# Per-tile gram set sizes with a finer split for the last tile, and a separate row-shaped final layer and store for the last tile with a new batch-to-tile mapping

A Trainium2 kernel in raw Bass, reviewed for correctness before it was run.

## The reference

~~~python
import numpy as np
import jax
import jax.numpy as jnp
def _softmax(x, axis=-1):
    return jax.nn.softmax(x, axis=axis)
def _gelu(x):
    return jax.nn.gelu(x, approximate=True)
def _silu(x):
    return jax.nn.silu(x)
def _sigmoid(x):
    return jax.nn.sigmoid(x)
def _layernorm(x, axis=-1, eps=1e-05):
    m = jnp.mean(x, axis=axis, keepdims=True)
    v = jnp.var(x, axis=axis, keepdims=True)
    return (x - m) / jnp.sqrt(v + eps)
def _scatter_add(tgt, idx, src, axis=0):
    return tgt.at[idx].add(src)
def _segment_sum(src, seg, n):
    return jax.ops.segment_sum(src, seg, n)
kernel_name = 'mk_dlrm_tower_d1_rec_r8_db43e5'
def setup_inputs(seed: int=0):
    np.random.seed(seed)
    _w = jnp.asarray
    def _rec_inputs():
        import jax
        import jax.numpy as jnp
        _tk = jax.random.key(seed)
        ids = jnp.stack([jax.random.randint(jax.random.fold_in(_tk, 200 + f), (512,), 0, v, jnp.int32) for f, v in enumerate([1000, 1250, 1250, 12500, 1000, 1250, 12500, 1000, 125000, 1250, 1250, 1000, 1000, 1000, 1250, 1000, 12500, 1000, 12500, 12500, 1250, 1250, 12500, 1000, 1250, 12500])], axis=1)
        tbl_0 = 0.05 * jax.random.normal(jax.random.fold_in(_tk, 500 + 0), (1000, 128), jnp.float32)
        tbl_1 = 0.05 * jax.random.normal(jax.random.fold_in(_tk, 500 + 1), (1250, 128), jnp.float32)
        tbl_2 = 0.05 * jax.random.normal(jax.random.fold_in(_tk, 500 + 2), (1250, 128), jnp.float32)
        tbl_3 = 0.05 * jax.random.normal(jax.random.fold_in(_tk, 500 + 3), (12500, 128), jnp.float32)
        tbl_4 = 0.05 * jax.random.normal(jax.random.fold_in(_tk, 500 + 4), (1000, 128), jnp.float32)
        tbl_5 = 0.05 * jax.random.normal(jax.random.fold_in(_tk, 500 + 5), (1250, 128), jnp.float32)
        tbl_6 = 0.05 * jax.random.normal(jax.random.fold_in(_tk, 500 + 6), (12500, 128), jnp.float32)
        tbl_7 = 0.05 * jax.random.normal(jax.random.fold_in(_tk, 500 + 7), (1000, 128), jnp.float32)
        tbl_8 = 0.05 * jax.random.normal(jax.random.fold_in(_tk, 500 + 8), (125000, 128), jnp.float32)
        tbl_9 = 0.05 * jax.random.normal(jax.random.fold_in(_tk, 500 + 9), (1250, 128), jnp.float32)
        tbl_10 = 0.05 * jax.random.normal(jax.random.fold_in(_tk, 500 + 10), (1250, 128), jnp.float32)
        tbl_11 = 0.05 * jax.random.normal(jax.random.fold_in(_tk, 500 + 11), (1000, 128), jnp.float32)
        tbl_12 = 0.05 * jax.random.normal(jax.random.fold_in(_tk, 500 + 12), (1000, 128), jnp.float32)
        tbl_13 = 0.05 * jax.random.normal(jax.random.fold_in(_tk, 500 + 13), (1000, 128), jnp.float32)
        tbl_14 = 0.05 * jax.random.normal(jax.random.fold_in(_tk, 500 + 14), (1250, 128), jnp.float32)
        tbl_15 = 0.05 * jax.random.normal(jax.random.fold_in(_tk, 500 + 15), (1000, 128), jnp.float32)
        tbl_16 = 0.05 * jax.random.normal(jax.random.fold_in(_tk, 500 + 16), (12500, 128), jnp.float32)
        tbl_17 = 0.05 * jax.random.normal(jax.random.fold_in(_tk, 500 + 17), (1000, 128), jnp.float32)
        tbl_18 = 0.05 * jax.random.normal(jax.random.fold_in(_tk, 500 + 18), (12500, 128), jnp.float32)
        tbl_19 = 0.05 * jax.random.normal(jax.random.fold_in(_tk, 500 + 19), (12500, 128), jnp.float32)
        tbl_20 = 0.05 * jax.random.normal(jax.random.fold_in(_tk, 500 + 20), (1250, 128), jnp.float32)
        tbl_21 = 0.05 * jax.random.normal(jax.random.fold_in(_tk, 500 + 21), (1250, 128), jnp.float32)
        tbl_22 = 0.05 * jax.random.normal(jax.random.fold_in(_tk, 500 + 22), (12500, 128), jnp.float32)
        tbl_23 = 0.05 * jax.random.normal(jax.random.fold_in(_tk, 500 + 23), (1000, 128), jnp.float32)
        tbl_24 = 0.05 * jax.random.normal(jax.random.fold_in(_tk, 500 + 24), (1250, 128), jnp.float32)
        tbl_25 = 0.05 * jax.random.normal(jax.random.fold_in(_tk, 500 + 25), (12500, 128), jnp.float32)
        _rk = jax.random.fold_in(_tk, 7)
        r_dense_x = -0.000514642 + 1.00011 * jax.random.normal(jax.random.fold_in(_rk, 101), (512, 128), jnp.float32)
        W_top1 = 0.0456912 * jax.random.normal(jax.random.fold_in(_tk, 801), (479, 512), jnp.float32)
        W_top2 = 0.0441942 * jax.random.normal(jax.random.fold_in(_tk, 802), (512, 256), jnp.float32)
        W_top3 = 0.0625 * jax.random.normal(jax.random.fold_in(_tk, 803), (256, 1), jnp.float32)
        b_top1 = jnp.zeros((512,), jnp.float32)
        b_top2 = jnp.zeros((256,), jnp.float32)
        return (r_dense_x, ids, tbl_0, tbl_1, tbl_2, tbl_3, tbl_4, tbl_5, tbl_6, tbl_7, tbl_8, tbl_9, tbl_10, tbl_11, tbl_12, tbl_13, tbl_14, tbl_15, tbl_16, tbl_17, tbl_18, tbl_19, tbl_20, tbl_21, tbl_22, tbl_23, tbl_24, tbl_25, W_top1, b_top1, W_top2, b_top2, W_top3)
    r_dense_x, ids, tbl_0, tbl_1, tbl_2, tbl_3, tbl_4, tbl_5, tbl_6, tbl_7, tbl_8, tbl_9, tbl_10, tbl_11, tbl_12, tbl_13, tbl_14, tbl_15, tbl_16, tbl_17, tbl_18, tbl_19, tbl_20, tbl_21, tbl_22, tbl_23, tbl_24, tbl_25, W_top1, b_top1, W_top2, b_top2, W_top3 = _rec_inputs()
    def _L0_rec_setup():
        import jax, jax.numpy as jnp
        import numpy as np
        F = 26
        D = 128
        B = 2048
        _TRIU_I, _TRIU_J = np.triu_indices(F + 1, k=1)
        _TRIU_I = jnp.asarray(_TRIU_I)
        _TRIU_J = jnp.asarray(_TRIU_J)
        key = jax.random.key(seed)
        k1, k2 = jax.random.split(key)
        sparse_x = jax.random.normal(k1, (B, F, D), dtype=jnp.float32)
        dense_x = jax.random.normal(k2, (B, D), dtype=jnp.float32)
        return {'sparse_x': sparse_x, 'dense_x': dense_x}
    _L0_rec_all = _L0_rec_setup()
    _L0_rec_in = {k: v for k, v in _L0_rec_all.items() if k in ()}
    del _L0_rec_all
    return {'r_dense_x': r_dense_x, 'ids': ids, 'tbl_0': tbl_0, 'tbl_1': tbl_1, 'tbl_2': tbl_2, 'tbl_3': tbl_3, 'tbl_4': tbl_4, 'tbl_5': tbl_5, 'tbl_6': tbl_6, 'tbl_7': tbl_7, 'tbl_8': tbl_8, 'tbl_9': tbl_9, 'tbl_10': tbl_10, 'tbl_11': tbl_11, 'tbl_12': tbl_12, 'tbl_13': tbl_13, 'tbl_14': tbl_14, 'tbl_15': tbl_15, 'tbl_16': tbl_16, 'tbl_17': tbl_17, 'tbl_18': tbl_18, 'tbl_19': tbl_19, 'tbl_20': tbl_20, 'tbl_21': tbl_21, 'tbl_22': tbl_22, 'tbl_23': tbl_23, 'tbl_24': tbl_24, 'tbl_25': tbl_25, 'W_top1': W_top1, 'b_top1': b_top1, 'W_top2': W_top2, 'b_top2': b_top2, 'W_top3': W_top3}
def reference(r_dense_x, ids, tbl_0, tbl_1, tbl_2, tbl_3, tbl_4, tbl_5, tbl_6, tbl_7, tbl_8, tbl_9, tbl_10, tbl_11, tbl_12, tbl_13, tbl_14, tbl_15, tbl_16, tbl_17, tbl_18, tbl_19, tbl_20, tbl_21, tbl_22, tbl_23, tbl_24, tbl_25, W_top1, b_top1, W_top2, b_top2, W_top3):
    import jax
    import jax.numpy as jnp
    def _L0_rec_ref(sparse_x, dense_x):
        import jax, jax.numpy as jnp
        import numpy as np
        F = 26
        D = 128
        B = 2048
        _TRIU_I, _TRIU_J = np.triu_indices(F + 1, k=1)
        _TRIU_I = jnp.asarray(_TRIU_I)
        _TRIU_J = jnp.asarray(_TRIU_J)
        combined = jnp.concatenate([sparse_x, dense_x[:, None, :]], axis=1)
        interact = jnp.einsum('bfd,bgd->bfg', combined, combined)
        return interact[:, _TRIU_I, _TRIU_J]
    e = jnp.stack([tbl_0[ids[:, 0]], tbl_1[ids[:, 1]], tbl_2[ids[:, 2]], tbl_3[ids[:, 3]], tbl_4[ids[:, 4]], tbl_5[ids[:, 5]], tbl_6[ids[:, 6]], tbl_7[ids[:, 7]], tbl_8[ids[:, 8]], tbl_9[ids[:, 9]], tbl_10[ids[:, 10]], tbl_11[ids[:, 11]], tbl_12[ids[:, 12]], tbl_13[ids[:, 13]], tbl_14[ids[:, 14]], tbl_15[ids[:, 15]], tbl_16[ids[:, 16]], tbl_17[ids[:, 17]], tbl_18[ids[:, 18]], tbl_19[ids[:, 19]], tbl_20[ids[:, 20]], tbl_21[ids[:, 21]], tbl_22[ids[:, 22]], tbl_23[ids[:, 23]], tbl_24[ids[:, 24]], tbl_25[ids[:, 25]]], axis=1)
    z = _L0_rec_ref(e, r_dense_x)
    z = z.reshape(z.shape[0], -1)
    h = jnp.concatenate([z, r_dense_x], axis=1)
    h = jnp.maximum(h @ W_top1 + b_top1, 0.0)
    h = jnp.maximum(h @ W_top2 + b_top2, 0.0)
    y = h @ W_top3
    return y
_drawn_inputs = setup_inputs
def setup_inputs(seed=0):
    import zlib
    import numpy as np
    out = dict(_drawn_inputs(seed))
    spreads = {'b_top1': (0.0, 0.1), 'b_top2': (0.0, 0.1)}
    factors = {}
    for name, (base, spread) in spreads.items():
        noise = np.random.default_rng([zlib.crc32(name.encode()), seed]).standard_normal(out[name].shape)
        drawn = base * np.exp(spread * noise) if base else spread * noise
        out[name] = jnp.asarray(drawn.astype(out[name].dtype))
    for name, factor in factors.items():
        out[name] = (out[name] * factor).astype(out[name].dtype)
    return out
~~~

## The kernel before

This version passed the check below.

~~~python
from contextlib import ExitStack
import numpy as np
import concourse.bass as bass
from concourse import mybir
P = 128
B = 512
D = 128
N_FIELDS = 26
N_SLOTS = 27
N1, N2 = 512, 256
TILES = B // P
Q = 4
G = P // Q
PAD = 32
ONEHOT = [0, 4, 7, 11, 12, 13, 15, 17, 23, 1]
FIELD_ROWS = [1000] * 9 + [1250]
CHUNKS = [-(-n // P) for n in FIELD_ROWS]
MAX_CHUNKS = max(CHUNKS)
GATHERED = [f for f in range(N_FIELDS) if f not in ONEHOT]
NG = len(GATHERED)
NO = len(ONEHOT)
SLOT_FIELD = [N_FIELDS] + GATHERED + ONEHOT
BANKS = [range(n, n + 4) for n in range(1, NG + 1, 4)]
LAST_BANKS = BANKS[:-1] + [range(NG - 3, NG), range(NG, NG + 1)]
BANK_SLOTS = [BANKS] * (TILES - 1) + [LAST_BANKS]
TR_BEFORE = [sum(len(banks) for banks in BANK_SLOTS[:t]) for t in range(TILES + 1)]
TR_OUT = [[sum((len(banks) + 1 - p) // 2 for banks in BANK_SLOTS[:t]) for t in range(TILES + 1)] for p in (0, 1)]
DVE_CHUNKS = {8: ((0, 1), (2,), (3, 4)), 10: ((0, 1, 2), (3,), (4, 5))}
SHARED_COLS = {8: 192, 10: 368}
DVE_PARTS = 4
SPREAD_AT = (0, 32)
SPREAD_ROWS = SPREAD_AT[1] + NO
WARM_UP = (4, 10)
WEIGHTS_AFTER = 3
TABLES = 2
WEIGHTS = 6 * 16
REST = 4
NJ = N_SLOTS - 1
SET_G = 8
HALF = Q // 2
SETS = G // SET_G
GRAM_BANKS = 3
RECTS = [(1, 2)] + [(j, 3) for j in range(3, N_SLOTS, 3)]
NC = 3
def shared(o):
    return sum(len(cs) for cs in DVE_CHUNKS[CHUNKS[o]])
def act_cols(o):
    return (CHUNKS[o] - shared(o)) * B - SHARED_COLS[CHUNKS[o]]
def rest_pieces(o):
    at = [CHUNKS[o] * r // REST for r in range(REST + 1)]
    return [slice(at[r], at[r + 1]) for r in range(REST)]
def rect_at(r):
    return sum(nj * (j0 + nj - 1) for j0, nj in RECTS[:r])
N_PACKED = rect_at(len(RECTS))
assert N_PACKED <= NC * P
ACT_RECTS_EARLY = [8, 7, 6]
ACT_RECTS_LATE = [5, 4]
LAST_CHUNKS = (2, 1, 0)
assert rect_at(7) <= 2 * P and rect_at(5) <= P and rect_at(6) >= P
EARLY_J = RECTS[6][0] - 1
ALU = mybir.AluOpType
ACT = mybir.ActivationFunctionType
F32 = mybir.dt.float32
F16 = mybir.dt.float16
F32R = mybir.dt.float32r
BF16 = mybir.dt.bfloat16
I32 = mybir.dt.int32
def tower(nc, dense, ids, ids_by_field, tables, w1_pairs, w1_dense, b1, w2, b2, w3, out):
    with ExitStack() as ctx:
        def sb(name, shape, dt=F32):
            return ctx.enter_context(nc.sbuf_tensor(name, shape, dt))
        def psum(name, shape):
            return ctx.enter_context(nc.psum_tensor(name, shape, F32))
        def sem(name):
            return ctx.enter_context(nc.semaphore(name))
        ids_sb = sb("ids_sb", [P, TILES, N_FIELDS], I32)
        dense_sb = sb("dense_sb", [P, TILES, D])
        rows = sb("rows", [P, TILES, NG, D])
        xt = sb("xt", [P, TILES, P, PAD])
        dense_t = sb("dense_t", [P, TILES, P])
        gram_sb = sb("gram_sb", [P, NJ, G])
        pairs = sb("pairs", [P, NJ, PAD])
        packed = sb("packed", [P, NC * P])
        pairs_t = sb("pairs_t", [P, NC, P])
        h1 = sb("h1", [P, N1 // P, P])
        h2 = sb("h2", [P, N2 // P, P])
        y_sb = sb("y_sb", [P, TILES])
        w1p_sb = sb("w1p_sb", [P, NC, N1])
        w1d_sb = sb("w1d_sb", [P, N1])
        w2_sb = sb("w2_sb", [P, N1 // P, N2])
        w3_sb = sb("w3_sb", [P, N2 // P])
        b1_sb = sb("b1_sb", [P, N1 // P])
        b2_sb = sb("b2_sb", [P, N2 // P])
        ident = sb("ident", [P, P])
        zeros = sb("zeros", [P, B], BF16)
        row_of = sb("row_of", [P, MAX_CHUNKS], I32)
        field_of = sb("field_of", [P, NO], I32)
        row_f = sb("row_f", [P, MAX_CHUNKS])
        row_neg = sb("row_neg", [P, MAX_CHUNKS])
        field_ids = sb("field_ids", [NO, B], I32)
        field_ids16 = sb("field_ids16", [P, B], F16)
        ids_again = sb("ids_again", [SPREAD_ROWS, B], F16)
        select = sb("select", [P, NO, P], F16)
        select_again = sb("select_again", [SPREAD_ROWS, NO, P], F16)
        onehot = sb("onehot", [P, 2, MAX_CHUNKS, B], F32R)
        table = sb("table", [P, TABLES, MAX_CHUNKS, D])
        high = sb("high", [P, 2, MAX_CHUNKS, D], F32R)
        low = sb("low", [P, 2, MAX_CHUNKS, D], F32R)
        tr_ps = [psum(f"tr_ps{i}", [P, 4, P]) for i in range(2)]
        gram_ps = [psum(f"gram_ps{i}", [P, 512]) for i in range(GRAM_BANKS)]
        act_ps = psum("act_ps", [P, 512])
        dve_ps = psum("dve_ps", [P, 512])
        top_ps = psum("top_ps", [P, 4, P])
        pick_ps = gram_ps[1:]
        ids_ps_dve = [dve_ps, gram_ps[0]]
        ids_ps_act = [act_ps[:], top_ps[:].rearrange("p c n -> p (c n)")]
        h1_ps = [act_ps[:, 0:P], act_ps[:, P:2 * P], dve_ps[:, 0:P], dve_ps[:, P:2 * P]]
        h1_ps_last = [act_ps[:, 0:P], tr_ps[1][:, 0, :], dve_ps[:, 0:P], tr_ps[0][:, 0, :]]
        back_ps_last = [gram_ps[2][:, 0:P], gram_ps[1][:, 0:P], gram_ps[0][:, 0:P]]
        h2_ps = [top_ps[:, 0, :], top_ps[:, 1, :]]
        h2_ps_last = [act_ps[:, 0:P], dve_ps[:, 0:P]]
        y_ps = top_ps[:, 2, 0:1]
        ids_in = sem("ids_in")
        dense_in = sem("dense_in")
        weights_in = sem("weights_in")
        field_ids_in = sem("field_ids_in")
        table_in = [sem(f"table_in{i}") for i in range(TABLES)]
        gathered = [[sem(f"gathered{t}_{n}") for n in range(len(BANK_SLOTS[t]))] for t in range(TILES)]
        zeros_ready = sem("zeros_ready")
        ident_zero = sem("ident_zero")
        ident_ready = sem("ident_ready")
        row_ready = sem("row_ready")
        pad_zero = sem("pad_zero")
        row_f_ready = sem("row_f_ready")
        row_neg_ready = sem("row_neg_ready")
        select_ready = sem("select_ready")
        ids16_zero = sem("ids16_zero")
        ids16_ready = sem("ids16_ready")
        spread_again = sem("spread_again")
        ids_spread = sem("ids_spread")
        distance_ready = sem("distance_ready")
        high_ready = sem("high_ready")
        onehot_dve = sem("onehot_dve")
        onehot_act = sem("onehot_act")
        low_ready = sem("low_ready")
        pick_done = sem("pick_done")
        pick_out = sem("pick_out")
        dense_ready = sem("dense_ready")
        dense_out = sem("dense_out")
        tr_ready = sem("tr_ready")
        tr_out_dve = sem("tr_out_dve")
        tr_out_act = sem("tr_out_act")
        gram_ready = sem("gram_ready")
        gram_out_dve = sem("gram_out_dve")
        gram_out_act = sem("gram_out_act")
        pairs_ready = sem("pairs_ready")
        packed_dve = sem("packed_dve")
        packed_act = sem("packed_act")
        last_packed_act = sem("last_packed_act")
        last_back_ready = sem("last_back_ready")
        last_back_out = [sem(f"last_back_out{c}") for c in range(NC)]
        back_ready = sem("back_ready")
        back_out_dve = sem("back_out_dve")
        back_out_act = sem("back_out_act")
        h1_ready = sem("h1_ready")
        h1_out_dve = sem("h1_out_dve")
        h1_out_act = sem("h1_out_act")
        h2_ready = sem("h2_ready")
        h2_out_dve = sem("h2_out_dve")
        h2_out_act = sem("h2_out_act")
        y_ready = sem("y_ready")
        y_out = sem("y_out")
        stored = sem("stored")
        block = ctx.enter_context(nc.Block())
        def gram_block(s, q):
            return gram_sb[PAD * q:PAD * q + NJ, :, s * SET_G:(s + 1) * SET_G]
        def gram_block_ps(t, s, q):
            v = gram_ps[(t * SETS + s) % GRAM_BANKS][PAD * q:PAD * q + NJ, 0:SET_G * HALF * NJ]
            v = v.rearrange("i (g n) -> i g n", g=SET_G)
            r = q % HALF
            return v[:, :, r * NJ:(r + 1) * NJ].rearrange("i g j -> i j g")
        def group_order(bank, w):
            return bank[:, 0:w, :].rearrange("d s (q g) -> d g q s", q=Q)
        def tile_slots(t, n):
            slots = BANK_SLOTS[t][n]
            return xt[:, t, :, slots[0]:slots[-1] + 1].rearrange("d (g q) s -> d g q s", q=Q)
        def rect(r):
            j0, nj = RECTS[r]
            ni = j0 + nj - 1
            to = packed[:, rect_at(r):rect_at(r) + nj * ni].rearrange("p (j i) -> p j i", j=nj)
            return to, pairs[:, j0 - 1:j0 - 1 + nj, 0:ni]
        @block.sync
        def _(sp):
            sp.dma_start(ids_sb[:], ids.rearrange("(p t) f -> p t f", t=TILES)).then_inc(ids_in, 16)
            for o, f in enumerate(ONEHOT):
                if o == TABLES:
                    sp.wait_ge(select_ready, 1)
                    sp.dma_start(select_again[SPREAD_AT[1]:SPREAD_ROWS], select[0:NO]).then_inc(spread_again, 16)
                    sp.wait_ge(ids16_ready, 1)
                    sp.dma_start(ids_again[SPREAD_AT[1]:SPREAD_ROWS], field_ids16[0:NO]).then_inc(spread_again, 16)
                if o >= TABLES:
                    sp.wait_ge(low_ready, REST * (o - TABLES + 1))
                sp.dma_start(table[:, o % TABLES, 0:CHUNKS[o]], tables[f].rearrange("(p c) d -> p c d", c=CHUNKS[o])
                             ).then_inc(table_in[o % TABLES], 16)
                if o == TABLES - 1:
                    sp.dma_start(dense_sb[:], dense.rearrange("(p t) d -> p t d", t=TILES)).then_inc(dense_in, 16)
                if o == WEIGHTS_AFTER:
                    sp.dma_start(w1p_sb[:], w1_pairs).then_inc(weights_in, 16)
                    sp.dma_start(w1d_sb[:], w1_dense).then_inc(weights_in, 16)
                    sp.dma_start(w2_sb[:], w2.rearrange("(c k) n -> k c n", k=P)).then_inc(weights_in, 16)
                    sp.dma_start(w3_sb[:], w3).then_inc(weights_in, 16)
                    sp.dma_start(b1_sb[:], b1).then_inc(weights_in, 16)
                    sp.dma_start(b2_sb[:], b2).then_inc(weights_in, 16)
            sp.wait_ge(y_out, TILES)
            sp.dma_start(out.rearrange("(p t) o -> p (t o)", t=TILES), y_sb[:]).then_inc(stored, 16)
            sp.wait_ge(stored, 16)
        @block.gpsimd
        def _(pool):
            pool.memset(ident[:], 0.0).then_inc(ident_zero, 1)
            pool.iota(field_of[:], pattern=[[1, NO]], base=0, channel_multiplier=0).then_inc(row_ready, 1)
            pool.iota(row_of[:], pattern=[[P, MAX_CHUNKS]], base=0, channel_multiplier=1).then_inc(row_ready, 1)
            pool.wait_ge(ident_zero, 1)
            pool.affine_select(out=ident[:], in_=ident[:], compare_op=ALU.not_equal, fill=1.0, base=0,
                               pattern=[[-1, P]], channel_multiplier=1).then_inc(ident_ready, 1)
            pool.wait_ge(ids_in, 16)
            for t in range(TILES):
                for n in range(len(BANK_SLOTS[t])):
                    for s in BANK_SLOTS[t][n]:
                        f = SLOT_FIELD[s]
                        pool.indirect_dma_start(rows[:, t, s - 1, :], None, tables[f],
                                                bass.IndirectOffsetOnAxis(ids_sb[:, t, f:f + 1], 0)
                                                ).then_inc(gathered[t][n], 16)
        @block.scalar
        def _(act):
            act.dma_start(field_ids[:], ids_by_field).then_inc(field_ids_in, 16)
            def picked(o):
                act.wait_ge(pick_done, o + 1)
                act.activation(xt[:, :, :, NG + 1 + o], pick_ps[o % 2][:].rearrange("d (t p) -> d t p", t=TILES),
                               ACT.Copy).then_inc(pick_out, 1)
            def transposed(t, banks):
                for n in banks:
                    if n % 2 == 1:
                        act.wait_ge(tr_ready, TR_BEFORE[t] + n + 1)
                        act.activation(tile_slots(t, n), group_order(tr_ps[1], len(BANK_SLOTS[t][n])), ACT.Copy
                                       ).then_inc(tr_out_act, 1)
            def gram(t, sets=range(SETS)):
                for s in sets:
                    act.wait_ge(gram_ready, t * SETS + (s + 1))
                    for q in (0, 1):
                        last = act.activation(gram_block(s, q), gram_block_ps(t, s, q), ACT.Copy)
                    last.then_inc(gram_out_act, 1)
            def back(n):
                act.wait_ge(back_ready, n)
                act.activation(pairs_t[:, 0:NC - 1, :].rearrange("k c p -> k (c p)"), gram_ps[0][:, 0:(NC - 1) * P],
                               ACT.Copy).then_inc(back_out_act, 1)
            def back_last(c, n):
                act.wait_ge(last_back_ready, n)
                act.activation(pairs_t[:, c, :], back_ps_last[c], ACT.Copy).then_inc(last_back_out[c], 1)
            def first_layer(n):
                act.wait_ge(h1_ready, n * (N1 // P))
                for m in (0, 1):
                    act.activation(h1[:, m, :], h1_ps[m], ACT.Relu, bias=b1_sb[:, m:m + 1]).then_inc(h1_out_act, 1)
            def second_layer(n):
                act.wait_ge(h2_ready, n)
                for m in (0, 1):
                    last = act.activation(h2[:, m, :], h2_ps[m], ACT.Relu, bias=b2_sb[:, m:m + 1])
                last.then_inc(h2_out_act, 1)
            def third_layer(n):
                act.wait_ge(y_ready, n)
                act.activation(y_sb[:, n - 1:n], y_ps, ACT.Copy).then_inc(y_out, 1)
            def pack(n):
                act.wait_ge(pairs_ready, 2 * n)
                for r in ACT_RECTS_EARLY:
                    act.activation(*rect(r), ACT.Copy)
                act.wait_ge(pairs_ready, 2 * n + 1)
                for r in ACT_RECTS_LATE:
                    last = act.activation(*rect(r), ACT.Copy)
                last.then_inc(packed_act, 1)
            def act_part(o, c):
                cols = SHARED_COLS[CHUNKS[o]]
                return (0, cols) if c == shared(o) else ((c - shared(o)) * B - cols, 0)
            def onehots(o):
                part = onehot[:, o % 2].rearrange("k c b -> k (c b)")[:, CHUNKS[o] * B - act_cols(o):CHUNKS[o] * B]
                act.wait_ge(ids_spread, o + 1)
                if o >= 2:
                    act.wait_ge(pick_done, o - 1)
                for c in range(shared(o), CHUNKS[o]):
                    at, cols = act_part(o, c)
                    last = act.activation(part[:, at:at + B - cols], ids_ps_act[o % 2][:, cols:], ACT.Abs,
                                          bias=row_neg[:, c:c + 1])
                last.then_inc(distance_ready, 1)
                act.wait_ge(table_in[o % TABLES], 16 * (o // TABLES + 1))
                act.activation(high[:, o % 2, 0:CHUNKS[o]], table[:, o % TABLES, 0:CHUNKS[o]], ACT.Copy).then_inc(high_ready, 1)
                act.wait_ge(distance_ready, o + 1)
                act.activation(part, part.bitcast(F32), ACT.Relu, scale=-1.0, bias=1.0).then_inc(onehot_act, 1)
            act.wait_ge(row_f_ready, 1)
            act.activation(row_neg[:], row_f[:], ACT.Copy, scale=-1.0).then_inc(row_neg_ready, 1)
            act.wait_ge(row_neg_ready, 1)
            for o in range(NO):
                onehots(o)
                if o >= 1:
                    picked(o - 1)
                if o == 2:
                    act.wait_ge(dense_ready, 1)
                    act.activation(xt[:, :, :, 0].rearrange("d t (g q) -> d t g q", q=Q),
                                   tr_ps[0][:, :, :].rearrange("d t (q g) -> d t g q", q=Q), ACT.Copy)
                    act.activation(dense_t[:], tr_ps[0][:, :, :], ACT.Copy).then_inc(dense_out, 1)
                if o == NO - 3:
                    transposed(0, (1,))
                if o == NO - 2:
                    transposed(0, (3,))
            transposed(1, (1,))
            picked(NO - 1)
            transposed(1, (3,))
            act.wait_ge(pairs_ready, 1)
            gram(0)
            pack(1)
            gram(1)
            back(1)
            transposed(2, (1,))
            act.wait_ge(weights_in, WEIGHTS)
            pack(2)
            first_layer(1)
            second_layer(1)
            back(2)
            transposed(2, (3,))
            third_layer(1)
            first_layer(2)
            gram(2)
            pack(3)
            transposed(3, (1,))
            second_layer(2)
            back(3)
            third_layer(2)
            transposed(3, (3,))
            first_layer(3)
            gram(3)
            act.wait_ge(pairs_ready, 2 * TILES)
            for r in ACT_RECTS_EARLY:
                last = act.activation(*rect(r), ACT.Copy)
                if r == 7:
                    last.then_inc(last_packed_act, 1)
            back_last(2, 1)
            act.wait_ge(pairs_ready, 2 * TILES + 1)
            for r in ACT_RECTS_LATE:
                act.activation(*rect(r), ACT.Copy).then_inc(last_packed_act, 1)
            back_last(0, 3)
            second_layer(TILES - 1)
            for k, m in enumerate((0, 1)):
                act.wait_ge(h1_ready, (TILES - 1) * (N1 // P) + 2 * k + 1)
                act.activation(h1[:, m, :], h1_ps_last[m], ACT.Relu, bias=b1_sb[:, m:m + 1]).then_inc(h1_out_act, 1)
            third_layer(TILES - 1)
            act.wait_ge(h2_ready, TILES)
            act.activation(h2[:, 0, :], h2_ps_last[0], ACT.Relu, bias=b2_sb[:, 0:1]).then_inc(h2_out_act, 1)
            third_layer(TILES)
        @block.vector
        def _(dve):
            dve.memset(zeros[:], 0.0).then_inc(zeros_ready, 1)
            dve.wait_ge(row_ready, 2)
            dve.tensor_copy(row_f[:], row_of[:]).then_inc(row_f_ready, 1)
            dve.wait_ge(row_f_ready, 1)
            dve.tensor_scalar(select[:], field_of[:].rearrange("k (o p) -> k o p", p=1
                                                               ).to_broadcast([P, NO, P]),
                              row_f[:, 0:1], None, ALU.is_equal).then_inc(select_ready, 1)
            dve.memset(field_ids16[:], 0.0).then_inc(ids16_zero, 1)
            dve.wait_ge(field_ids_in, 16)
            dve.wait_ge(ids16_zero, 1)
            dve.tensor_copy(field_ids16[0:NO], field_ids[:]).then_inc(ids16_ready, 1)
            for t in (0, 1):
                dve.memset(xt[:, t, :, N_SLOTS:PAD], 0.0).then_inc(pad_zero, 1)
            def transposed(t, banks):
                for n in banks:
                    if n % 2 == 0:
                        dve.wait_ge(tr_ready, TR_BEFORE[t] + n + 1)
                        dve.tensor_copy(tile_slots(t, n), group_order(tr_ps[0], len(BANK_SLOTS[t][n]))
                                        ).then_inc(tr_out_dve, 1)
            def whole_chunks(o, part):
                cs = DVE_CHUNKS[CHUNKS[o]][part]
                shape = [P, len(cs), B]
                dve.tensor_tensor(onehot[:, o % 2, cs[0]:cs[-1] + 1],
                                  ids_ps_dve[o % 2][:].rearrange("k (c b) -> k c b", c=1).to_broadcast(shape),
                                  row_f[:, cs[0]:cs[-1] + 1].rearrange("k (c b) -> k c b", b=1).to_broadcast(shape),
                                  ALU.is_equal).then_inc(onehot_dve, 1)
            def shared_chunk(o):
                c, cols = shared(o), SHARED_COLS[CHUNKS[o]]
                dve.tensor_scalar(onehot[:, o % 2, c, 0:cols], ids_ps_dve[o % 2][:, 0:cols], row_f[:, c:c + 1], None,
                                  ALU.is_equal).then_inc(onehot_dve, 1)
            def rest(o, r):
                b, piece = o % 2, rest_pieces(o)[r]
                dve.tensor_tensor(low[:, b, piece], table[:, o % TABLES, piece], high[:, b, piece].bitcast(F32),
                                  ALU.subtract).then_inc(low_ready, 1)
            dve.wait_ge(ids_spread, 1)
            whole_chunks(0, 0)
            shared_chunk(0)
            whole_chunks(0, 1)
            whole_chunks(0, 2)
            for o in range(NO - 1):
                dve.wait_ge(high_ready, o + 1)
                rest(o, 0)
                dve.wait_ge(ids_spread, o + 2)
                if o >= 1:
                    dve.wait_ge(pick_done, o)
                whole_chunks(o + 1, 0)
                if o == NO - 3:
                    transposed(0, (0,))
                if o == NO - 2:
                    transposed(0, (2,))
                rest(o, 1)
                shared_chunk(o + 1)
                rest(o, 2)
                whole_chunks(o + 1, 1)
                rest(o, 3)
                whole_chunks(o + 1, 2)
            dve.wait_ge(high_ready, NO)
            for r in range(REST):
                rest(NO - 1, r)
            def gram(t, sets=range(SETS)):
                for s in sets:
                    dve.wait_ge(gram_ready, t * SETS + (s + 1))
                    for q in (2, 3):
                        last = dve.tensor_copy(gram_block(s, q), gram_block_ps(t, s, q))
                    last.then_inc(gram_out_dve, 1)
            def squares(n):
                dve.wait_ge(gram_out_act, n * SETS)
                dve.wait_ge(gram_out_dve, n * SETS)
                if n > 1:
                    dve.wait_ge(packed_act, n - 1)
                for j in (slice(EARLY_J, NJ), slice(0, EARLY_J)):
                    dve.transpose(pairs[:, j].rearrange("p j i -> p (j i)"), gram_sb[:, j].rearrange("p j g -> p (j g)")
                                  ).then_inc(pairs_ready, 1)
            def pack(n):
                dve.wait_ge(pairs_ready, 2 * n + 1)
                for r in range(len(RECTS)):
                    if r not in ACT_RECTS_EARLY + ACT_RECTS_LATE:
                        last = dve.tensor_copy(*rect(r))
                last.then_inc(packed_dve, 1)
            def back(n):
                dve.wait_ge(back_ready, n)
                dve.tensor_copy(pairs_t[:, NC - 1, :], gram_ps[1][:, 0:P]).then_inc(back_out_dve, 1)
            def first_layer(n):
                dve.wait_ge(h1_ready, n * (N1 // P))
                for m in (2, 3):
                    dve.tensor_scalar(h1[:, m, :], h1_ps[m], b1_sb[:, m:m + 1], 0.0, ALU.add, ALU.max
                                      ).then_inc(h1_out_dve, 1)
            transposed(1, (0,))
            dve.memset(packed[:, N_PACKED:], 0.0)
            dve.memset(xt[:, 2, :, N_SLOTS:PAD], 0.0).then_inc(pad_zero, 1)
            dve.memset(gram_sb[:], 0.0).then_inc(pairs_ready, 1)
            transposed(1, (2,))
            dve.wait_ge(pairs_ready, 1)
            gram(0)
            squares(1)
            pack(1)
            gram(1)
            back(1)
            transposed(2, (0,))
            dve.memset(xt[:, 3, :, N_SLOTS:PAD], 0.0).then_inc(pad_zero, 1)
            squares(2)
            pack(2)
            dve.wait_ge(weights_in, WEIGHTS)
            first_layer(1)
            transposed(2, (2,))
            back(2)
            first_layer(2)
            gram(2)
            squares(3)
            pack(3)
            transposed(3, (0,))
            back(3)
            transposed(3, (2, 4))
            first_layer(3)
            gram(3)
            squares(TILES)
            pack(TILES)
            dve.wait_ge(last_back_ready, 2)
            dve.tensor_copy(pairs_t[:, 1, :], back_ps_last[1]).then_inc(last_back_out[1], 1)
            for k, m in enumerate((2, 3)):
                dve.wait_ge(h1_ready, (TILES - 1) * (N1 // P) + 2 * k + 2)
                dve.tensor_scalar(h1[:, m, :], h1_ps_last[m], b1_sb[:, m:m + 1], 0.0, ALU.add, ALU.max
                                  ).then_inc(h1_out_dve, 1)
            dve.wait_ge(h2_ready, TILES + 1)
            dve.tensor_scalar(h2[:, 1, :], h2_ps_last[1], b2_sb[:, 1:2], 0.0, ALU.add, ALU.max
                              ).then_inc(h2_out_dve, 1)
        @block.tensor
        def _(pe):
            def spread_first(o):
                for ps in (ids_ps_dve[o % 2], ids_ps_act[o % 2]):
                    last = pe.matmul(ps[:], select[:, o, :], field_ids16[:], start=True, stop=True)
                last.then_inc(ids_spread, 1)
            def spread(o):
                pe.matmul(ids_ps_dve[o % 2][:], select[0:NO, o, :], field_ids16[0:NO, :], start=True, stop=True)
                again = slice(SPREAD_AT[1], SPREAD_ROWS)
                pe.matmul(ids_ps_act[o % 2], select_again[again, o, :], ids_again[again, :], start=True, stop=True
                          ).then_inc(ids_spread, 1)
            def pick_high(o):
                b = o % 2
                if o >= 2:
                    pe.wait_ge(pick_out, o - 1)
                pe.wait_ge(high_ready, o + 1)
                for c in range(CHUNKS[o]):
                    if c == 0:
                        pe.wait_ge(onehot_dve, DVE_PARTS * o + 1)
                    elif c == DVE_CHUNKS[CHUNKS[o]][1][0]:
                        pe.wait_ge(onehot_dve, DVE_PARTS * o + 3)
                    elif c == DVE_CHUNKS[CHUNKS[o]][2][0]:
                        pe.wait_ge(onehot_dve, DVE_PARTS * o + 4)
                    elif c == shared(o):
                        pe.wait_ge(onehot_act, o + 1)
                    pe.matmul(pick_ps[b][:], high[:, b, c, :], onehot[:, b, c, :], start=(c == 0), stop=False)
            def pick_low(o):
                b = o % 2
                for r, piece in enumerate(rest_pieces(o)):
                    pe.wait_ge(low_ready, REST * o + r + 1)
                    for c in range(piece.start, piece.stop):
                        last = pe.matmul(pick_ps[b][:], low[:, b, c, :], onehot[:, b, c, :], start=False,
                                         stop=(c == CHUNKS[o] - 1))
                last.then_inc(pick_done, 1)
            def transposes(t, banks):
                for n in banks:
                    slots = BANK_SLOTS[t][n]
                    pe.wait_ge(gathered[t][n], 16 * len(slots))
                    before = TR_OUT[n % 2][t] + n // 2
                    if before:
                        pe.wait_ge((tr_out_dve, tr_out_act)[n % 2], before)
                    elif n == 0:
                        pe.wait_ge(dense_out, 1)
                    for s in slots:
                        last = pe.transpose(tr_ps[n % 2][:, s - slots[0], :], rows[:, t, s - 1, :], ident[:])
                    last.then_inc(tr_ready, 1)
            def gram(t):
                pe.wait_ge(tr_out_dve, TR_OUT[0][t + 1])
                pe.wait_ge(tr_out_act, TR_OUT[1][t + 1])
                for s in range(SETS):
                    n = t * SETS + s
                    if n >= GRAM_BANKS:
                        pe.wait_ge(gram_out_act, n - GRAM_BANKS + 1)
                        pe.wait_ge(gram_out_dve, n - GRAM_BANKS + 1)
                    for k in range(SET_G):
                        g = s * SET_G + k
                        for h in range(Q // HALF):
                            pair = xt[:, t, Q * g + HALF * h:Q * g + HALF * (h + 1), :]
                            weights = pair.rearrange("d q i -> d (q i)")[:, 0:(HALF - 1) * PAD + NJ]
                            at = h * HALF * PAD
                            last = pe.matmul(gram_ps[n % GRAM_BANKS][at:at + (HALF - 1) * PAD + NJ,
                                                                     k * HALF * NJ:(k + 1) * HALF * NJ],
                                             weights, pair[:, :, 1:N_SLOTS], start=True, stop=True)
                    last.then_inc(gram_ready, 1)
            def dense_part(t, parts=range(N1 // P)):
                if t:
                    pe.wait_ge(h1_out_act, 2 * t)
                    pe.wait_ge(h1_out_dve, 2 * t)
                ps = h1_banks(t)
                for m in parts:
                    pe.matmul(ps[m], w1d_sb[:, m * P:(m + 1) * P], dense_t[:, t, :],
                              start=(m % 2 == 0 or t == TILES - 1), stop=False, skip_group_check=True)
            def back(t):
                pe.wait_ge(gram_out_act, max(t + 1, 2) * SETS)
                pe.wait_ge(gram_out_dve, max(t + 1, 2) * SETS)
                pe.wait_ge(packed_act, t + 1)
                pe.wait_ge(packed_dve, t + 1)
                for c in range(NC):
                    last = pe.transpose(gram_ps[0][:, c * P:(c + 1) * P] if c < NC - 1 else gram_ps[1][:, 0:P],
                                        packed[:, c * P:(c + 1) * P], ident[:])
                last.then_inc(back_ready, 1)
            def back_last(c):
                if c == 2:
                    pe.wait_ge(last_packed_act, 1)
                elif c == 1:
                    pe.wait_ge(last_packed_act, 2)
                else:
                    pe.wait_ge(last_packed_act, 3)
                    pe.wait_ge(packed_dve, TILES)
                pe.transpose(back_ps_last[c], packed[:, c * P:(c + 1) * P], ident[:]).then_inc(last_back_ready, 1)
            def first_layer_last(c, last):
                pe.wait_ge(last_back_out[c], 1)
                for m in (0, 2, 1, 3):
                    made = pe.matmul(h1_ps_last[m], w1p_sb[:, c, m * P:(m + 1) * P], pairs_t[:, c, :],
                                     start=False, stop=last, skip_group_check=True)
                    if last:
                        made.then_inc(h1_ready, 1)
            def h1_banks(t):
                return h1_ps_last if t == TILES - 1 else h1_ps
            def first_layer(t, parts):
                pe.wait_ge(back_out_act, t + 1)
                pe.wait_ge(back_out_dve, t + 1)
                for m in parts:
                    for c in range(NC):
                        last = pe.matmul(h1_banks(t)[m], w1p_sb[:, c, m * P:(m + 1) * P], pairs_t[:, c, :],
                                         start=False, stop=(c == NC - 1), skip_group_check=True)
                    last.then_inc(h1_ready, 1)
            def second_layer(t, parts=range(N2 // P)):
                if t:
                    pe.wait_ge(y_out, t)
                pe.wait_ge(h1_out_act, 2 * t + 2)
                pe.wait_ge(h1_out_dve, 2 * t + 2)
                for m in parts:
                    for c in range(N1 // P):
                        last = pe.matmul(h2_ps[m], w2_sb[:, c, m * P:(m + 1) * P], h1[:, c, :],
                                         start=(c == 0), stop=(c == N1 // P - 1))
                    if m == N2 // P - 1:
                        last.then_inc(h2_ready, 1)
            def second_layer_last(t):
                pe.wait_ge(h1_out_act, 2 * t + 1)
                pe.wait_ge(h1_out_dve, 2 * t + 1)
                for c, m in ((0, 0), (0, 1), (2, 0), (2, 1), (1, 0), (3, 0), (1, 1), (3, 1)):
                    if c % 2 and m == 0:
                        pe.wait_ge((h1_out_act, h1_out_dve)[c // 2], 2 * t + 2)
                    last = pe.matmul(h2_ps_last[m], w2_sb[:, c, m * P:(m + 1) * P], h1[:, c, :],
                                     start=(c == 0), stop=(c == 3))
                    if c == 3:
                        last.then_inc(h2_ready, 1)
            def third_layer(t):
                pe.wait_ge(h2_out_act, t + 1)
                if t:
                    pe.wait_ge(y_out, t)
                for c in range(N2 // P):
                    if t == TILES - 1 and c == 1:
                        pe.wait_ge(h2_out_dve, 1)
                    last = pe.matmul(y_ps, h2[:, c, :], w3_sb[:, c:c + 1], start=(c == 0),
                                     stop=(c == N2 // P - 1))
                last.then_inc(y_ready, 1)
            pe.wait_ge(zeros_ready, 1)
            for _ in range(WARM_UP[0]):
                pe.matmul(tr_ps[1][:].rearrange("p s n -> p (s n)"), zeros[:, 0:P], zeros[:], start=True, stop=True)
            pe.wait_ge(select_ready, 1)
            pe.wait_ge(ids16_ready, 1)
            spread_first(0)
            for _ in range(WARM_UP[1]):
                pe.matmul(tr_ps[1][:].rearrange("p s n -> p (s n)"), zeros[:, 0:P], zeros[:], start=True, stop=True)
            spread_first(1)
            for o in range(NO):
                pick_high(o)
                if o + 2 < NO:
                    if o == 0:
                        pe.wait_ge(spread_again, 2 * 16)
                    spread(o + 2)
                pick_low(o)
                if o == 1:
                    pe.wait_ge(ident_ready, 1)
                    pe.wait_ge(dense_in, 16)
                    for t in range(TILES):
                        last = pe.transpose(tr_ps[0][:, t, :], dense_sb[:, t, :], ident[:])
                    last.then_inc(dense_ready, 1)
                if o == NO - 4:
                    transposes(0, (0, 1))
                if o == NO - 3:
                    transposes(0, (2, 3))
                if o == NO - 2:
                    transposes(1, (0, 1))
            transposes(1, (2, 3))
            pe.wait_ge(pad_zero, 2)
            pe.wait_ge(pick_out, NO)
            gram(0)
            pe.wait_ge(weights_in, WEIGHTS)
            dense_part(0, (0, 1))
            gram(1)
            transposes(2, (0, 1))
            back(0)
            dense_part(0, (2, 3))
            first_layer(0, range(N1 // P))
            transposes(2, (2,))
            dense_part(1)
            second_layer(0)
            back(1)
            transposes(2, (3,))
            third_layer(0)
            first_layer(1, range(N1 // P))
            pe.wait_ge(pad_zero, TILES)
            gram(2)
            transposes(3, (0, 1))
            dense_part(2)
            second_layer(1)
            back(2)
            third_layer(1)
            first_layer(2, (0, 2))
            transposes(3, (2, 3))
            first_layer(2, (1,))
            transposes(3, (4,))
            first_layer(2, (3,))
            gram(3)
            dense_part(3, (0, 2, 1, 3))
            second_layer(2, (0,))
            back_last(2)
            second_layer(2, (1,))
            back_last(1)
            back_last(0)
            for c in LAST_CHUNKS:
                first_layer_last(c, c == LAST_CHUNKS[-1])
            third_layer(2)
            second_layer_last(3)
            third_layer(3)
def pair_row(i, j):
    a, b = sorted((SLOT_FIELD[i], SLOT_FIELD[j]))
    return a * (2 * N_SLOTS - a - 1) // 2 + (b - a - 1)
def kernel(**inputs):
    import concourse.bacc as bacc
    from concourse.bass_utils import run_bass_kernel_spmd as run
    a = {k: np.ascontiguousarray(v) for k, v in inputs.items()}
    w1 = a["W_top1"]
    n_pairs = N_SLOTS * (N_SLOTS - 1) // 2
    w1_pairs = np.zeros((P, NC, N1), w1.dtype)
    for r, (j0, nj) in enumerate(RECTS):
        for j in range(j0, j0 + nj):
            for i in range(j):
                c, k = divmod(rect_at(r) + (j - j0) * (j0 + nj - 1) + i, P)
                w1_pairs[k, c] = w1[pair_row(i, j)]
    laid = {
        "dense": a["r_dense_x"],
        "ids": a["ids"],
        "ids_by_field": np.ascontiguousarray(
            a["ids"].reshape(Q, G, TILES, N_FIELDS).transpose(3, 2, 1, 0).reshape(N_FIELDS, B)[ONEHOT]),
        "w1_pairs": w1_pairs,
        "w1_dense": np.ascontiguousarray(w1[n_pairs:]),
        "b1": np.ascontiguousarray(a["b_top1"].reshape(N1 // P, P).T),
        "w2": a["W_top2"],
        "b2": np.ascontiguousarray(a["b_top2"].reshape(N2 // P, P).T),
        "w3": np.ascontiguousarray(a["W_top3"].reshape(N2 // P, P).T),
    }
    for f in range(N_FIELDS):
        laid[f"table{f}"] = a[f"tbl_{f}"]
    for o, f in enumerate(ONEHOT):
        rows = np.zeros((CHUNKS[o] * P, D), a[f"tbl_{f}"].dtype)
        rows[0:len(a[f"tbl_{f}"])] = a[f"tbl_{f}"]
        laid[f"table{f}"] = np.ascontiguousarray(rows.reshape(CHUNKS[o], P, D).transpose(1, 0, 2)).reshape(CHUNKS[o] * P, D)
    nc = bacc.Bacc("TRN2", target_bir_lowering=False, num_devices=1)
    ap = {k: nc.dram_tensor(k, v.shape, mybir.dt.from_np(v.dtype), kind="ExternalInput").ap() for k, v in laid.items()}
    out = nc.dram_tensor("y", (B, 1), F32, kind="ExternalOutput").ap()
    tower(nc, ap["dense"], ap["ids"], ap["ids_by_field"], [ap[f"table{f}"] for f in range(N_FIELDS)],
          ap["w1_pairs"], ap["w1_dense"], ap["b1"], ap["w2"], ap["b2"], ap["w3"], out)
    return run(nc, [laid], core_ids=[0]).results[0]["y"]
~~~

## The change

The change shortens the tail of the last tile. Its gram work is cut into sets of 8, 8, 8, 4 and 4 groups, so that less evacuation is left after the last matmul. Its third layer uses `w3_sb` as the stationary operand and yields one row `y_row`, which is stored as a single contiguous run. The first three tiles are stored earlier from a three-column `y_sb`, and the host rearranges `dense` and `ids` so that the last tile holds the last 128 batch rows.

~~~diff
--- before.py
+++ after.py
@@ -35,11 +35,11 @@
 TABLES = 2
 WEIGHTS = 6 * 16
 REST = 4
 NJ = N_SLOTS - 1
-SET_G = 8
 HALF = Q // 2
-SETS = G // SET_G
+SETS = [[(g, 8) for g in range(0, G, 8)]] * (TILES - 1) + [[(0, 8), (8, 8), (16, 8), (24, 4), (28, 4)]]
+SETS_BEFORE = [sum(len(sets) for sets in SETS[:t]) for t in range(TILES + 1)]
 GRAM_BANKS = 3
 RECTS = [(1, 2)] + [(j, 3) for j in range(3, N_SLOTS, 3)]
 NC = 3
 def shared(o):
@@ -83,9 +83,10 @@
         packed = sb("packed", [P, NC * P])
         pairs_t = sb("pairs_t", [P, NC, P])
         h1 = sb("h1", [P, N1 // P, P])
         h2 = sb("h2", [P, N2 // P, P])
-        y_sb = sb("y_sb", [P, TILES])
+        y_sb = sb("y_sb", [P, TILES - 1])
+        y_row = sb("y_row", [1, P])
         w1p_sb = sb("w1p_sb", [P, NC, N1])
         w1d_sb = sb("w1d_sb", [P, N1])
         w2_sb = sb("w2_sb", [P, N1 // P, N2])
         w3_sb = sb("w3_sb", [P, N2 // P])
@@ -119,8 +120,9 @@
         back_ps_last = [gram_ps[2][:, 0:P], gram_ps[1][:, 0:P], gram_ps[0][:, 0:P]]
         h2_ps = [top_ps[:, 0, :], top_ps[:, 1, :]]
         h2_ps_last = [act_ps[:, 0:P], dve_ps[:, 0:P]]
         y_ps = top_ps[:, 2, 0:1]
+        y_row_ps = top_ps[0:1, 3, :]
         ids_in = sem("ids_in")
         dense_in = sem("dense_in")
         weights_in = sem("weights_in")
         field_ids_in = sem("field_ids_in")
@@ -171,13 +173,15 @@
         y_ready = sem("y_ready")
         y_out = sem("y_out")
         stored = sem("stored")
         block = ctx.enter_context(nc.Block())
-        def gram_block(s, q):
-            return gram_sb[PAD * q:PAD * q + NJ, :, s * SET_G:(s + 1) * SET_G]
+        def gram_block(t, s, q):
+            g, n = SETS[t][s]
+            return gram_sb[PAD * q:PAD * q + NJ, :, g:g + n]
         def gram_block_ps(t, s, q):
-            v = gram_ps[(t * SETS + s) % GRAM_BANKS][PAD * q:PAD * q + NJ, 0:SET_G * HALF * NJ]
-            v = v.rearrange("i (g n) -> i g n", g=SET_G)
+            n = SETS[t][s][1]
+            v = gram_ps[(SETS_BEFORE[t] + s) % GRAM_BANKS][PAD * q:PAD * q + NJ, 0:n * HALF * NJ]
+            v = v.rearrange("i (g n) -> i g n", g=n)
             r = q % HALF
             return v[:, :, r * NJ:(r + 1) * NJ].rearrange("i g j -> i j g")
         def group_order(bank, w):
             return bank[:, 0:w, :].rearrange("d s (q g) -> d g q s", q=Q)
@@ -190,9 +194,9 @@
             to = packed[:, rect_at(r):rect_at(r) + nj * ni].rearrange("p (j i) -> p j i", j=nj)
             return to, pairs[:, j0 - 1:j0 - 1 + nj, 0:ni]
         @block.sync
         def _(sp):
-            sp.dma_start(ids_sb[:], ids.rearrange("(p t) f -> p t f", t=TILES)).then_inc(ids_in, 16)
+            sp.dma_start(ids_sb[:], ids).then_inc(ids_in, 16)
             for o, f in enumerate(ONEHOT):
                 if o == TABLES:
                     sp.wait_ge(select_ready, 1)
                     sp.dma_start(select_again[SPREAD_AT[1]:SPREAD_ROWS], select[0:NO]).then_inc(spread_again, 16)
@@ -202,19 +206,21 @@
                     sp.wait_ge(low_ready, REST * (o - TABLES + 1))
                 sp.dma_start(table[:, o % TABLES, 0:CHUNKS[o]], tables[f].rearrange("(p c) d -> p c d", c=CHUNKS[o])
                              ).then_inc(table_in[o % TABLES], 16)
                 if o == TABLES - 1:
-                    sp.dma_start(dense_sb[:], dense.rearrange("(p t) d -> p t d", t=TILES)).then_inc(dense_in, 16)
+                    sp.dma_start(dense_sb[:], dense).then_inc(dense_in, 16)
                 if o == WEIGHTS_AFTER:
                     sp.dma_start(w1p_sb[:], w1_pairs).then_inc(weights_in, 16)
                     sp.dma_start(w1d_sb[:], w1_dense).then_inc(weights_in, 16)
                     sp.dma_start(w2_sb[:], w2.rearrange("(c k) n -> k c n", k=P)).then_inc(weights_in, 16)
                     sp.dma_start(w3_sb[:], w3).then_inc(weights_in, 16)
                     sp.dma_start(b1_sb[:], b1).then_inc(weights_in, 16)
                     sp.dma_start(b2_sb[:], b2).then_inc(weights_in, 16)
+            sp.wait_ge(y_out, TILES - 1)
+            sp.dma_start(out[0:(TILES - 1) * P].rearrange("(p t) o -> p (t o)", t=TILES - 1), y_sb[:]).then_inc(stored, 16)
             sp.wait_ge(y_out, TILES)
-            sp.dma_start(out.rearrange("(p t) o -> p (t o)", t=TILES), y_sb[:]).then_inc(stored, 16)
-            sp.wait_ge(stored, 16)
+            sp.dma_start(out[(TILES - 1) * P:].rearrange("p o -> o p"), y_row[:]).then_inc(stored, 16)
+            sp.wait_ge(stored, 2 * 16)
         @block.gpsimd
         def _(pool):
             pool.memset(ident[:], 0.0).then_inc(ident_zero, 1)
             pool.iota(field_of[:], pattern=[[1, NO]], base=0, channel_multiplier=0).then_inc(row_ready, 1)
@@ -242,13 +248,13 @@
                     if n % 2 == 1:
                         act.wait_ge(tr_ready, TR_BEFORE[t] + n + 1)
                         act.activation(tile_slots(t, n), group_order(tr_ps[1], len(BANK_SLOTS[t][n])), ACT.Copy
                                        ).then_inc(tr_out_act, 1)
-            def gram(t, sets=range(SETS)):
-                for s in sets:
-                    act.wait_ge(gram_ready, t * SETS + (s + 1))
+            def gram(t):
+                for s in range(len(SETS[t])):
+                    act.wait_ge(gram_ready, SETS_BEFORE[t] + s + 1)
                     for q in (0, 1):
-                        last = act.activation(gram_block(s, q), gram_block_ps(t, s, q), ACT.Copy)
+                        last = act.activation(gram_block(t, s, q), gram_block_ps(t, s, q), ACT.Copy)
                     last.then_inc(gram_out_act, 1)
             def back(n):
                 act.wait_ge(back_ready, n)
                 act.activation(pairs_t[:, 0:NC - 1, :].rearrange("k c p -> k (c p)"), gram_ps[0][:, 0:(NC - 1) * P],
@@ -351,9 +357,10 @@
                 act.activation(h1[:, m, :], h1_ps_last[m], ACT.Relu, bias=b1_sb[:, m:m + 1]).then_inc(h1_out_act, 1)
             third_layer(TILES - 1)
             act.wait_ge(h2_ready, TILES)
             act.activation(h2[:, 0, :], h2_ps_last[0], ACT.Relu, bias=b2_sb[:, 0:1]).then_inc(h2_out_act, 1)
-            third_layer(TILES)
+            act.wait_ge(y_ready, TILES)
+            act.activation(y_row[:], y_row_ps, ACT.Copy).then_inc(y_out, 1)
         @block.vector
         def _(dve):
             dve.memset(zeros[:], 0.0).then_inc(zeros_ready, 1)
             dve.wait_ge(row_ready, 2)
@@ -413,17 +420,17 @@
                 whole_chunks(o + 1, 2)
             dve.wait_ge(high_ready, NO)
             for r in range(REST):
                 rest(NO - 1, r)
-            def gram(t, sets=range(SETS)):
-                for s in sets:
-                    dve.wait_ge(gram_ready, t * SETS + (s + 1))
+            def gram(t):
+                for s in range(len(SETS[t])):
+                    dve.wait_ge(gram_ready, SETS_BEFORE[t] + s + 1)
                     for q in (2, 3):
-                        last = dve.tensor_copy(gram_block(s, q), gram_block_ps(t, s, q))
+                        last = dve.tensor_copy(gram_block(t, s, q), gram_block_ps(t, s, q))
                     last.then_inc(gram_out_dve, 1)
             def squares(n):
-                dve.wait_ge(gram_out_act, n * SETS)
-                dve.wait_ge(gram_out_dve, n * SETS)
+                dve.wait_ge(gram_out_act, SETS_BEFORE[n])
+                dve.wait_ge(gram_out_dve, SETS_BEFORE[n])
                 if n > 1:
                     dve.wait_ge(packed_act, n - 1)
                 for j in (slice(EARLY_J, NJ), slice(0, EARLY_J)):
                     dve.transpose(pairs[:, j].rearrange("p j i -> p (j i)"), gram_sb[:, j].rearrange("p j g -> p (j g)")
@@ -529,15 +536,15 @@
                     last.then_inc(tr_ready, 1)
             def gram(t):
                 pe.wait_ge(tr_out_dve, TR_OUT[0][t + 1])
                 pe.wait_ge(tr_out_act, TR_OUT[1][t + 1])
-                for s in range(SETS):
-                    n = t * SETS + s
+                for s, (first, groups) in enumerate(SETS[t]):
+                    n = SETS_BEFORE[t] + s
                     if n >= GRAM_BANKS:
                         pe.wait_ge(gram_out_act, n - GRAM_BANKS + 1)
                         pe.wait_ge(gram_out_dve, n - GRAM_BANKS + 1)
-                    for k in range(SET_G):
-                        g = s * SET_G + k
+                    for k in range(groups):
+                        g = first + k
                         for h in range(Q // HALF):
                             pair = xt[:, t, Q * g + HALF * h:Q * g + HALF * (h + 1), :]
                             weights = pair.rearrange("d q i -> d (q i)")[:, 0:(HALF - 1) * PAD + NJ]
                             at = h * HALF * PAD
@@ -553,10 +560,10 @@
                 for m in parts:
                     pe.matmul(ps[m], w1d_sb[:, m * P:(m + 1) * P], dense_t[:, t, :],
                               start=(m % 2 == 0 or t == TILES - 1), stop=False, skip_group_check=True)
             def back(t):
-                pe.wait_ge(gram_out_act, max(t + 1, 2) * SETS)
-                pe.wait_ge(gram_out_dve, max(t + 1, 2) * SETS)
+                pe.wait_ge(gram_out_act, SETS_BEFORE[max(t + 1, 2)])
+                pe.wait_ge(gram_out_dve, SETS_BEFORE[max(t + 1, 2)])
                 pe.wait_ge(packed_act, t + 1)
                 pe.wait_ge(packed_dve, t + 1)
                 for c in range(NC):
                     last = pe.transpose(gram_ps[0][:, c * P:(c + 1) * P] if c < NC - 1 else gram_ps[1][:, 0:P],
@@ -613,13 +620,16 @@
                 pe.wait_ge(h2_out_act, t + 1)
                 if t:
                     pe.wait_ge(y_out, t)
                 for c in range(N2 // P):
-                    if t == TILES - 1 and c == 1:
-                        pe.wait_ge(h2_out_dve, 1)
-                    last = pe.matmul(y_ps, h2[:, c, :], w3_sb[:, c:c + 1], start=(c == 0),
-                                     stop=(c == N2 // P - 1))
+                    last = pe.matmul(y_ps, h2[:, c, :], w3_sb[:, c:c + 1], start=(c == 0), stop=(c == N2 // P - 1))
                 last.then_inc(y_ready, 1)
+            def third_layer_last(t):
+                pe.wait_ge(h2_out_act, t + 1)
+                pe.wait_ge(y_out, t)
+                pe.matmul(y_row_ps, w3_sb[:, 0:1], h2[:, 0, :], start=True, stop=False)
+                pe.wait_ge(h2_out_dve, 1)
+                pe.matmul(y_row_ps, w3_sb[:, 1:2], h2[:, 1, :], start=False, stop=True).then_inc(y_ready, 1)
             pe.wait_ge(zeros_ready, 1)
             for _ in range(WARM_UP[0]):
                 pe.matmul(tr_ps[1][:].rearrange("p s n -> p (s n)"), zeros[:, 0:P], zeros[:], start=True, stop=True)
             pe.wait_ge(select_ready, 1)
@@ -687,12 +697,15 @@
             for c in LAST_CHUNKS:
                 first_layer_last(c, c == LAST_CHUNKS[-1])
             third_layer(2)
             second_layer_last(3)
-            third_layer(3)
+            third_layer_last(3)
 def pair_row(i, j):
     a, b = sorted((SLOT_FIELD[i], SLOT_FIELD[j]))
     return a * (2 * N_SLOTS - a - 1) // 2 + (b - a - 1)
+def by_tile(x):
+    n = (TILES - 1) * P
+    return np.ascontiguousarray(np.concatenate([x[:n].reshape(P, TILES - 1, -1), x[n:].reshape(P, 1, -1)], axis=1))
 def kernel(**inputs):
     import concourse.bacc as bacc
     from concourse.bass_utils import run_bass_kernel_spmd as run
     a = {k: np.ascontiguousarray(v) for k, v in inputs.items()}
@@ -704,12 +717,12 @@
             for i in range(j):
                 c, k = divmod(rect_at(r) + (j - j0) * (j0 + nj - 1) + i, P)
                 w1_pairs[k, c] = w1[pair_row(i, j)]
     laid = {
-        "dense": a["r_dense_x"],
-        "ids": a["ids"],
+        "dense": by_tile(a["r_dense_x"]),
+        "ids": by_tile(a["ids"]),
         "ids_by_field": np.ascontiguousarray(
-            a["ids"].reshape(Q, G, TILES, N_FIELDS).transpose(3, 2, 1, 0).reshape(N_FIELDS, B)[ONEHOT]),
+            by_tile(a["ids"]).reshape(Q, G, TILES, N_FIELDS).transpose(3, 2, 1, 0).reshape(N_FIELDS, B)[ONEHOT]),
         "w1_pairs": w1_pairs,
         "w1_dense": np.ascontiguousarray(w1[n_pairs:]),
         "b1": np.ascontiguousarray(a["b_top1"].reshape(N1 // P, P).T),
         "w2": a["W_top2"],
~~~

## The check

The check is the build for the chip, then a run in the instruction-level simulator with its race detector on. The run must end, and the outputs must be finite and agree with the reference within bounds. The ways it can end:

A. it passes
B. a data race: two accesses to the same memory (SBUF, PSUM or DRAM) that nothing orders, a PSUM bank conflict among them
C. a semaphore race: a wait that different increments can meet, or an increment or clear that is not ordered with a wait and can change what the wait sees
D. deadlock or hang: instructions wait on each other for ever, whether the build finds the cycle, the simulator stops, or the run times out
E. NaN or inf turns up in an output or on the way
F. wrong values: finite, but they differ from the reference by more than the check allows
G. a read of memory that was never written or still holds another tile's data, or an access out of bounds
H. the build refuses the kernel: no space, an operand or instruction that the hardware rules do not allow, or a check of the builder such as low-precision accumulation
I. the chip stops the program with an error

## The review, before the run

**Gram set counts.** `SETS_BEFORE` is [0, 4, 8, 12, 17].
- ACT and DVE each increment their `gram_out` semaphore once per set, 17 in all. `squares(4)` waits for 17 on both.
- `squares(1..3)` wait for 4, 8 and 12, and `back(0..2)` wait for 8, 8 and 12, as before.
- `gram_ready` also ends at 17, and the consumers wait for `SETS_BEFORE[t] + s + 1`. No use of `SETS` as an integer or of `SET_G` remains.

**Gram banks.** Last-tile sets n = 12..16 use banks 0, 1, 2, 0, 1.
- Set 15 waits for `gram_out` 13, so set 12 has left bank 0. Set 16 waits for 14, so set 13 has left bank 1.
- `back(2)` also wrote banks 0 and 1. `first_layer(2, ...)` waits for `back_out_act` and `back_out_dve` before `gram(3)`.
- `back_last` rewrites all three banks only after `last_packed_act`. That follows `pairs_ready` from `squares(4)`, which follows all 17 evacuations. The new last read of bank 1 is therefore covered.
- ACT reads quadrants 0 and 1 while DVE reads 2 and 3, so there is no bank-by-quadrant collision.

**Gram indices.** PE writes at `k * HALF * NJ` with k local to the set, up to column 208 for a set of 4. `gram_block_ps` views `0:n * HALF * NJ` with `g=n`. The destination `g:g+n` covers 24..28 and 28..32. Both shapes are [26, 26, n].

**Row-shaped final layer.** `pe.matmul(y_row_ps, w3_sb[:, 0:1], h2[:, 0, :], ...)` has a [128, 1] stationary and a [128, 128] moving operand. It gives [1, 128], which matches `top_ps[0:1, 3, :]`.
- The bank also holds `y_ps` and `h2_ps`. The Trainium skill's PSUM page says a first matmul clears written bits over the bank in its quadrants, but not data. No other group is open in `top_ps`, and `pe.wait_ge(y_out, t)` with t = 3 orders ACT's last read of `y_ps` first.
- The second matmul accumulates onto bits that the first has just set.
- `h2_out_act` reaches 3 + 1 = 4 and `h2_out_dve` reaches 1. `y_ready` reaches 4 before ACT reads `y_row_ps`.
- ACT issues `third_layer(TILES - 1)` before its last `h2` write, so the wait on `y_out` 3 closes no cycle.

**Stores.** `y_sb` has columns 0..2, written by `third_layer(1..3)`, and SP waits for `y_out` 3. `y_row` follows at 4. Both stores add to `stored`, but the only wait is for 2 * 16, the full total. The DRAM ranges 0:384 and 384:512 are disjoint. The view `"p o -> o p"` has unit stride on its last dimension.

**Batch mapping.** This is the place that deserves the least trust.
- `by_tile` puts row 3p + t at [p, t] for t < 3, and row 384 + p at [p, 3].
- The first store writes `y_sb[p, t]` to 3p + t. In `y_row`, column m is the same index that was output partition m when `h2` was stationary, so it goes to 384 + m.
- `ids_by_field` reshapes the same [128, 4, 26] array to (Q, G, TILES, F), so its columns keep the t, g, q order of `xt`. `dense` and `ids` are laid as [128, 4, ...], matching `dense_sb` and `ids_sb`. All three inputs agree.

**Space.** The new `y_row` reserves 512 bytes on every partition. Summing the allocations gives roughly 211,050 bytes, or about 211,250 with padding. The SBUF page's figure of about 208 KiB usable is 212,992, so it fits with under 2 KiB spare. PSUM gains no bank.

**Numerics.** The final sum has the same 256 fp32 terms in two chunks. Every element read is written first.

Chances: A 91%, B 2%, C 1%, D 1%, E 0.5%, F 2%, G 0.5%, H 1.7%, I 0.3%.

Forecast: A

## The result

The version passed the check. It also gave the right result on a Trainium2 chip.

## Which parts matter

Each of these was run through the same check:

- the change without its part at lines 206 to 250 (from `sp.dma_start(dense_sb[:], dense.rearrange("(p t) d -> p t d", t=TILES)`) of the kernel before: was refused by the build ("ValueError: Input dims and shape must have the same length. input_dims = [["p", "t"], ["d"]], input_shape = [128, 4, 128] /   line 739, in kernel: tower(nc, ap["dense"], ap["ids"], ap["ids_by_field"], [ap[f"table{f}"] for f in range(N_FIELDS)], /   line 196, in tower: @block.sync")

## Why

**Set counts.** Only tile 3 has five sets, so `SETS_BEFORE` is [0, 4, 8, 12, 17].
- ACT and DVE each increment once per set through `last.then_inc(gram_out_act, 1)` and its DVE twin, reaching 17.
- `squares(4)` waits for that number with `dve.wait_ge(gram_out_act, SETS_BEFORE[n])` and the DVE line.
- A leftover count of 16 would have let the transposes read `gram_sb` before columns 28 to 31 of the last tile were in place (not run).

**Bank rotation.** The fifth set moves the last use of a bank. Sets 12 to 16 take banks 0, 1, 2, 0, 1.
- `pe.wait_ge(gram_out_act, n - GRAM_BANKS + 1)` and its DVE twin ask for 13 before set 15 and 14 before set 16. Sets 12 and 13 have been read by then.
- Bank 1 is now last read for set 16, and `back_last(1)` overwrites it. That transpose waits for `last_packed_act` at 2, which ACT reaches only after `pairs_ready` shows a transpose of `squares(4)`. Those transposes follow all 17 evacuations.

**Row result in `top_ps`.** `y_row_ps` shares its bank with `y_ps`.
- `pe.wait_ge(y_out, t)` with t = 3 puts ACT's third read of `y_ps` before the new write, so the two engines do not meet in quadrant 0.
- The first row matmul has `start=True` and the second `start=False`, with no other group open in the bank. The PSUM page of the Trainium skill says that the first clears the written bits and the second then adds.
- `h2_out_act` reaches 4 and `h2_out_dve` reaches 1, which is what `third_layer_last` waits for.

**Stores.** `y_out` is at least 3 when `y_sb` goes out and 4 when `y_row` does. The only wait on `stored` is for 32, the full total of both transfers, so no partial count is trusted. The output ranges 0 to 383 and 384 to 511 do not overlap.

**Batch order.** `by_tile` puts batch row 3p + t at [p, t] for t below 3, and row 384 + p at [p, 3].
- The first store returns column t of partition p to 3p + t, and `y_row` returns column p to 384 + p.
- `ids_by_field` is built from the same `by_tile(a["ids"])`, so the one-hot fields follow the same rows as the gathered ones.
- Leaving that one line on the old reshape would have kept every shape and mixed batch rows: finite, wrong values (not run).

**What the left-out part shows.** Without lines 206 to 250 the build stopped at the old load of `dense`, with "Input dims and shape must have the same length". The host now passes [128, 4, 128], and the old view names two dimensions. So the host layout and `sp.dma_start(dense_sb[:], dense)` must change together, and this half-done change was caught by the builder's rank check.

**Not settled.** That run stopped before the stores or any wait could be tried. No run here isolates the waits on `gram_out`, the wait on `y_out` 3 or the batch order. Those rest on reading the code and on the pass of the whole. Nothing shown measures whether the tail became shorter.

## On a chip

A chip run was made and gave the right result, so correctness there is shown for that run. The order of the PE write after ACT's read in `top_ps` rests on the semaphore waits in the code, and the PSUM page says that two engines meeting in one bank and quadrant raise an error or spoil data. Speed on the chip is not shown.

## The review in hindsight

The forecast was right. Two steps decided it. The first counted 17 evacuations against every wait and saw that bank 1 now has a later last reader, closing it through `squares(4)` and `last_packed_act`. The second followed `by_tile` through both stores and through `ids_by_field`, a place where an error could have kept all shapes legal and given wrong values.

The review also noted that `dense` and `ids` are laid as [128, 4, ...] "matching `dense_sb` and `ids_sb`". The run with a part left out turned on that layout of `dense`: with the old load kept, the builder refused it.

The space sum holds when added up again: about 211,050 bytes against about 208 KiB. No real flaw in the reasoning shows; the per-wait claims were not tested singly by any run.

## What to carry to other kernels

When the host layout of an input gains a dimension, check every device view of it: here the builder refused the old two-dimension `rearrange` on the three-dimension array. When one trip gets a different number of pieces, replace every product of trip and count by a running sum, and work out again which piece last uses each rotating PSUM bank. When two DMAs in flight share a semaphore, a partial count does not show which bytes have landed, as the DMA page of the Trainium skill explains; check that the wait is for the full total.
